# A change to a kernel

A Trainium2 kernel in raw Bass. Each change is traced through the code before it is run; then its result is given, and at the end why.

## The inputs

The reference program's inputs, by name, type and shape:

~~~text
x: float32 [1250, 768]
src: int32 [20000]
dst: int32 [20000]
edge_type_34: int32 [20000]
L0_gnn_W1: float32 [768, 768]
L0_gnn_b1: float32 [768]
L0_gnn_W2: float32 [768, 768]
L0_gnn_b2: float32 [768]
L1_gnn_W_rel: float32 [34, 768, 768]
L1_gnn_W_root: float32 [768, 768]
L1_gnn_b_rgcn: float32 [768]
L1_gnn_W_gcn: float32 [768, 768]
L1_gnn_b_gcn: float32 [768]
L2_gnn_W1: float32 [768, 768]
L2_gnn_att_src1: float32 [768]
L2_gnn_att_dst1: float32 [768]
L2_gnn_b1: float32 [768]
L2_gnn_W2: float32 [768, 768]
L2_gnn_att_src2: float32 [768]
L2_gnn_att_dst2: float32 [768]
L2_gnn_b2: float32 [768]
L3_gnn_W: float32 [768, 768]
L3_gnn_b: float32 [768]
~~~

## The kernel

This version passes the check below. Parts that the changes do not touch are left out, as marked.

~~~python
from contextlib import ExitStack
import concourse.bass as bass
from concourse import mybir
P = 128
F32 = mybir.dt.float32
F32R = mybir.dt.float32r
I32 = mybir.dt.int32
U16 = mybir.dt.uint16
BF16 = mybir.dt.bfloat16
ALU = mybir.AluOpType
ACT = mybir.ActivationFunctionType
AX = mybir.AxisListType
ds = bass.ds
FAR = 1.0e30
# ... lines 15 to 17 left out
QUAD = 4
LAND = 2 * QUAD
PAIRS = LAND // 2
RING = 4
# ... lines 22 to 24 left out
        self.const = sem("pre_const")
        self.zeros = sem("pre_zeros")
        self.rows = sem("pre_rows")
# ... lines 28 to 32 left out
        self.eq_done = sem("pre_eq_done")
        self.recs = sem("pre_recs")
        self.rec_ready = sem("pre_rec_ready")
        self.rec_copy = sem("pre_rec_copy")
        self.chain = sem("pre_chain")
class AdjSems:
    def __init__(self, sem):
        self.self_hot = sem("adj_self_hot")
        self.hot = sem("adj_hot")
        self.mm = sem("adj_mm")
        self.evac = sem("adj_evac")
        self.turned = sem("adj_turned")
        self.copied = sem("adj_copied")
        self.inv = sem("adj_inv")
        self.root = sem("adj_root")
        self.deg_max = sem("adj_deg_max")
        self.deg_turned = sem("adj_deg_turned")
        self.low_ctl = sem("adj_low_ctl")
        self.dinv = sem("adj_dinv")
# ... lines 52 to 62 stand in the diff
        self.got = [sem(f"rel_got{k}") for k in range(RING)]
        self.ready = sem("rel_ready")
        self.wgot = [sem(f"rel_wgot{k}") for k in range(RING)]
        self.copied = sem("rel_copied")
        self.whigh = sem("rel_whigh")
        self.h_back = sem("rel_h_back")
        self.turned = sem("rel_turned")
        self.high = sem("rel_high")
        self.low = sem("rel_low")
        self.mm = sem("rel_mm")
# ... lines 73 to 77 left out
        self.copied = sem("sum_copied")
        self.turned = sem("sum_turned")
        self.high = sem("sum_high")
        self.low = sem("sum_low")
        self.mm = sem("sum_mm")
# ... lines 83 to 86 left out
        self.ofree = sem("sum_ofree")
# ... lines 88 to 92 left out
        self.turned = sem(f"{name}_turned")
# ... lines 94 to 99 left out
        self.chain = sem(f"{name}_chain")
# ... lines 101 to 103 left out
        self.copied, self.turned, self.high, self.low, self.mm, self.ohigh, self.ofree = sems
        self.first, self.last = first, first + tiles
class Aggregation:
    def __init__(self, sem, name, sems, first, tiles, residual, normed, attention):
        self.high, self.low, self.mm, self.ofree = sems
        self.first, self.last = first, first + tiles
# ... lines 110 to 119 left out
def gnn_stack(nc, A, out):
    x, src, dst, rel = A["x"], A["src"], A["dst"], A["edge_type_34"]
    N, D = x.shape
    E = src.shape[0]
    NR = A["L1_gnn_W_rel"].shape[0]
    KB = D // P
    KG = KB // 2
    HF = D // 2
    NT = -(-N // P)
    NP = NT * P
    EC = -(-E // P)
    ECP = -(-(EC + QUAD - 1) // QUAD) * QUAD
    EFULL = E // P
    ELAST = E - EFULL * P
    CH = 2 * NR + (E - 1) // P
    CH = -(-CH // RING) * RING
    RC = CH + 1
    RIN = RC + RING + 1
# ... lines 138 to 140 left out
    x_state = nc.dram_tensor("x_state", (NP, D), F32).ap()
    h_table = nc.dram_tensor("h_table", (NP, D), F32).ap()
    records = nc.dram_tensor("records", (P * RC, 3), I32).ap()
# ... lines 144 to 146 left out
    with ExitStack() as ctx:
        def sb(name, shape, dt):
            return ctx.enter_context(nc.sbuf_tensor(name, shape, dt))
        def sem(name):
            return ctx.enter_context(nc.semaphore(name))
        adj = sb("adj", [P, NT, NP], U16)
        h_act = sb("h_act", [P, NT, D], F32)
        xw = sb("xw", [P, 2, NT, D + 2], F32R)
        w_a = sb("w_a", [P, 2, KB, D], F32R)
        land = sb("land", [P, KB + 4, D], F32)
        w_raw, rows = land[:, 0:KB, :], land[:, KB:KB + 4, :]
        y_ring = land[:, 0:LAND, :]
        agg_w = sb("agg_w", [P, 2, NT, P], F32R)[:]
        h_t = sb("h_t", [P, 2, KB, P], F32R)
        bias = rows[:, 3, :]
        iota_n = sb("iota_n", [P, NP], U16)
        ident = sb("ident", [P, P], F32)
        ones = sb("ones", [P, P], F32)
        ident_bf = sb("ident_bf", [P, P], BF16)
        consts = sb("consts", [P, 3], F32)
# ... lines 167 to 174 stand in the diff
        ctl_quad = sb("ctl_quad", [1, NT + 1], I32)
        ctl_col = sb("ctl_col", [1, NT], I32)
        ctl_low = sb("ctl_low", [1, 1], I32)
        deg = sb("deg", [P, NT], F32)
        dinv = sb("dinv", [P, NT], F32)
        att = sb("att", [P, 2, NT], F32)
        att_two = sb("att_two", [P, 2, 1], F32)
        seg_max = sb("seg_max", [P, 2, NT], F32)
# ... lines 183 to 187 left out
        small = bias[:, 0:8 * n_small].rearrange("p (a n) -> p a n", a=8)
# ... lines 189 to 191 left out
        w_slot = [w_a[:], w_b]
        x_ring = h_act[:, NT - RING:NT, :]
        y_part = xw[:, :, 0:LAND, 0:D]
        h_flat = h_act[:].rearrange("p t d -> p (t d)")
        rows_flat = rows.rearrange("p a d -> p (a d)")
        raw_flat = w_raw.rearrange("p k d -> p (k d)")
# ... lines 198 to 210 stand in the diff
        logit = [rows_flat[:, g * (NP // 2):(g + 1) * (NP // 2)].rearrange("p (s d) -> p s d", d=P) for g in range(2)]
        agg_flat = agg_f.rearrange("p a s d -> p (a s d)")
        low_best = raw_flat[:, 0:NP]
        att_junk = [raw_flat[:, 2 * NP + k * D:2 * NP + (k + 1) * D] for k in range(2)]
        pen = raw_flat[:, NP:NP + NP // 2].bitcast(BF16).rearrange("p (u n) -> p u n", u=2)
        xtile = rows[:, 2, :]
        att_rows = [xtile, bias]
# ... lines 218 to 225 stand in the diff
        stage_b = rows_flat[0:32, 3 * P:6 * P].bitcast(I32).rearrange("p (a n) -> p a n", a=3)
        float_a = rows_flat[:, 6 * P:9 * P].rearrange("p (a n) -> p a n", a=3)
        float_b = rows_flat[0:32, 9 * P:12 * P].rearrange("p (a n) -> p a n", a=3)
        col_up = rows_flat[:, 12 * P:12 * P + ECP]
        col_down = rows_flat[:, 12 * P + ECP:12 * P + 2 * ECP]
        work0 = 54 * P
        work_i = h_flat[:, work0:work0 + ECP].bitcast(I32)
        work_f = h_flat[:, work0 + ECP:work0 + 2 * ECP]
        col_no = h_flat[:, work0 + 2 * ECP:work0 + 3 * ECP]
        before = h_flat[:, work0 + 3 * ECP:work0 + 3 * ECP + P]
        ps = ctx.enter_context(nc.psum_tensor("ps", [P, 8, 512], F32))
        ps_flat = ps[:].rearrange("p b n -> p (b n)")
        turn_bank = (0, 1, 6)
        def turn_out(k):
# ... lines 240 to 245 stand in the diff
            return ap.rearrange("p (h n) -> p h n", h=2)
        LIST = ["L0a", "L0b"] + ["rel"] * NR + ["root", "L1", "L2a", "L2b", "L3"]
        w_no = {n: LIST.index(n) for n in ("L0a", "L0b", "rel", "root", "L1", "L2a", "L2b", "L3")}
        w_land = [sem(f"w_land{h}") for h in range(2)]
        bias_land = sem("bias_land")
        BIAS_ORDER = ("L0a", "L0b", "sum", "L1", "L2a", "L2b", "L3")
        w_high = sem("w_high")
        w_low = sem("w_low")
# ... lines 254 to 260 stand in the diff
        C = AdjSems(sem)
        LN = NormSems(sem)
        STAGES = ("L0a", "L0b", "L1", "L2a", "L2b", "L3")
        t_sems = [sem(f"t_{n}") for n in ("copied", "turned", "high", "low", "mm", "ohigh", "ofree")]
        g_sems = [sem(f"g_{n}") for n in ("high", "low", "mm", "ofree")]
        RESID = ("L0b", "L1", "L2b", "L3")
        T = {n: Transform(t_sems, i * NT, NT) for i, n in enumerate(STAGES)}
        G = {n: Aggregation(sem, "g" + n, g_sems, i * NT, NT, n in RESID, n != "L3", n in ("L2a", "L2b"))
             for i, n in enumerate(STAGES)}
        S = {n: ScoreSems(sem, "s" + n) for n in ("L2a", "L2b")}
        R = RelSems(sem)
# ... lines 272 to 275 left out
        BIAS = {"L0a": "L0_gnn_b1", "L0b": "L0_gnn_b2", "L1": "L1_gnn_b_gcn", "L2a": "L2_gnn_b1", "L2b": "L2_gnn_b2",
                "L3": "L3_gnn_b"}
        DENSE = {"L0a": "L0_gnn_W1", "L0b": "L0_gnn_W2", "root": "L1_gnn_W_root", "L1": "L1_gnn_W_gcn",
                 "L2a": "L2_gnn_W1", "L2b": "L2_gnn_W2", "L3": "L3_gnn_W"}
        BH = NT // 2
        def tile_pairs(eng, body):
            with eng.Fori(0, NT // 2 - 1) as i:
                for u in range(2):
                    body(2 * i + u, u, True, True)
            body(NT - 2, 0, True, False)
            body(NT - 1, 1, False, False)
# ... lines 287 to 289 left out
        def quads(eng, t):
            q0, q1 = bounds(eng, ctl_quad, t, QMAX)
            return q0, q1, eng.value_load(ctl_col[0:1, ds(t, 1)], min_val=0, max_val=EC - 1)
        def column(c0, q, q0, k, last=ECP - 1):
            return nc.s_assert_within(c0 + q * QUAD + k - q0 * QUAD, 0, last,
                                      skip_runtime_bounds_check_because="a tile's quads end within the padded columns")
# ... lines 296 to 299 left out
        def tile_rows(ap, t):
            return ap[:, ds(t, 1), :].rearrange("p a d -> p (a d)")
        def landed(q, k):
            return y_ring[:, ds(q % 2 * QUAD + k, 1), :].rearrange("p a d -> p (a d)")
        def part(a, q, k):
            return y_part[:, a, ds(q % 2 * QUAD + k, 1), :].rearrange("p a d -> p (a d)")
        def score_row(t, which):
# ... lines 307 to 312 stand in the diff
            for a, v in enumerate((src, dst, rel)):
                sp.dma_start(stage_b[0:EFULL - P, a, :], v[P * P:EFULL * P].rearrange("(j i) -> j i", i=P))\
# ... lines 315 to 320 stand in the diff
            sp.dma_start(message_rows[:, EC:ECP, :], zero_rows)\
              .then_inc(x_ready, 16)
# ... lines 323 to 331 stand in the diff
                    half_weights(h, w)
            def bias_row(name, after, count):
                sp.wait_ge(after, count)
                sp.dma_start(bias, A[name].rearrange("(a d) -> a d", a=1).broadcast_to([P, D])).then_inc(bias_land, 16)
            def residual_tiles(n):
                g = G[n]
                if n not in S:
                    sp.wait_ge(T[n].turned, KG * T[n].last)
                    sp.dma_start(x_place(n, 0), x_state[0:P, :]).then_inc(x_land[0], 16)
                def one(t, u, more, _):
# ... lines 342 to 351 left out
                    if n != "L3":
                        sp.dma_start(x_state[ds(t * P, P), :], xtile).then_inc(g.xout, 16)
# ... lines 354 to 356 left out
                        sp.dma_start(out[t * P:N, :], xtile[0:LASTROWS, :]).then_inc(g.xout, 16)
                    if n == "L0b":
                        sp.wait_ge(g.table, 16 * t)
                        sp.wait_ge(g.act, t + 1)
                        sp.dma_start(h_table[ds(t * P, P), :], tile_rows(h_act, t)).then_inc(g.table, 16)
                tile_pairs(sp, one)
# ... lines 363 to 384 stand in the diff
            dense_weights(w_no["rel"], w_rel[0])
            residual_tiles("L0b")
            with sp.Fori(1, NR) as r:
                for h in range(2):
                    sp.wait_ge(w_low, r * 2 + (w_no["rel"] * 2 - 1 + h))
                    sp.dma_start(w_raw[:, 3 * h:3 * h + 3, :],
                                 w_rel[ds(r, 1), 3 * h * P:3 * (h + 1) * P, :].rearrange("a (k p) d -> p (a k) d", p=P))\
                      .then_inc(w_land[h], 16)
# ... lines 393 to 412 left out
            residual_tiles("L1")
# ... lines 414 to 428 left out
            residual_tiles("L3")
        @block.gpsimd
        def _(pool):
# ... lines 432 to 448 left out
            pool.iota(col_down, pattern=[[-1, ECP]], base=ECP, channel_multiplier=0,
                      allow_small_or_imprecise_dtypes=True).then_inc(pre.const, 1)
            pool.wait_ge(pre.const, 11)
            pool.affine_select(out=ident[:], in_=ident[:], compare_op=ALU.not_equal, fill=1.0, base=0,
                               pattern=[[-1, P]], channel_multiplier=1).then_inc(pre.const, 1)
            pool.affine_select(out=before[:], in_=before[:], compare_op=ALU.is_gt, fill=0.0, base=0,
                               pattern=[[1, P]], channel_multiplier=-1).then_inc(pre.const, 1)
            pool.memset(rec_init[:, :, 0:2], 0).then_inc(pre.const, 1)
            pool.iota(rec_init[:, :, 2:3], pattern=[[0, RIN // 2], [P, 2], [1, 1]], base=ECP * P, channel_multiplier=1).then_inc(pre.const, 1)
# ... lines 458 to 479 stand in the diff
            pool.memset(rec_in[:, RC:RIN, 0:2], 0).then_inc(R.addr, 1)
            pool.dma_start(rec_in[:, 0:RC, :], records.rearrange("(p c) w -> p c w", p=P)).then_inc(rec_back, 16)
            pool.wait_ge(rec_back, 16)
            def gather(c, k, copies):
                pool.tensor_copy(gather_at[:, k, :], rec_in[:, ds(c, 1), 0:2].rearrange("p a w -> p (a w)"))\
                    .then_inc(R.addr, 1)
                pool.wait_ge(R.addr, copies)
                pool.sem_inc(turn_taken, 1)
                pool.indirect_dma_start(out=x_ring[:, k, :], out_offset=None, in_=h_table,
                                        in_offset=bass.IndirectOffsetOnAxis(gather_at[:, k, 0:1], 0)).then_inc(R.got[k], 16)
            def gather_weight(k):
                pool.indirect_dma_start(out=w_at[:, k:k + 1], out_offset=None, in_=inv_table,
                                        in_offset=bass.IndirectOffsetOnAxis(gather_at[:, k, 1:2], 0)).then_inc(R.wgot[k], 16)
# ... lines 493 to 533 left out
        def _(act):
            def split_high(n, slot, after, count):
                act.wait_ge(after, count)
                for h in range(2):
                    act.wait_ge(w_land[h], n * 16 + 16)
                    act.activation(w_slot[slot][:, 0, 3 * h:3 * h + 3, :], w_raw[:, 3 * h:3 * h + 3, :], ACT.Copy)\
                       .then_inc(w_high, 1)
# ... lines 541 to 547 left out
            def transform(n):
                s = T[n]
                turn_high(s, s.first, False)
                def one(t, u, more, _):
                    if more:
                        turn_high(s, t + (s.first + 1), True)
                    act.wait_ge(s.mm, KG * t + KG * (s.first + 1))
                    act.activation(halves(tile_rows(xw[:, 0, :, 0:D], t)), acc_out(u), ACT.Copy,
                                   scale=dinv[:, ds(t, 1)] if n not in S else 1.0).then_inc(s.ohigh, 1)
                    if n in S:
                        act.wait_ge(S[n].kept, t + 1)
                        act.wait_ge(S[n].best, 2 * t)
                        for k in range(2):
                            act.activation(pen[:, k, :], adj[:, ds(t, 1), k * (NP // 2):(k + 1) * (NP // 2)]
                                           .rearrange("p a n -> p (a n)"), ACT.Relu,
                                           bias=consts[:, 1:2], scale=-FAR).then_inc(S[n].pen, 1)
                tile_pairs(act, one)
            def root_and_relu(s, t, root):
                if root:
                    act.wait_ge(s.stat, t + 1)
                    act.activation(mv[:, 2:3], mv[:, 1:2], ACT.Sqrt, bias=consts[:, 0:1]).then_inc(s.root, 1)
                act.wait_ge(s.norm, t + 1)
                act.activation(tile_rows(h_act, t), tile_rows(h_act, t), ACT.Relu).then_inc(s.act, 1)
# ... lines 571 to 585 left out
            def agg_gat(n, following):
                g, s = G[n], S[n]
                def weights(t, busy):
                    act.wait_ge(s.row, t + 1)
                    for k in range(2):
                        if busy:
                            act.wait_ge(g.low, 2 * t + (2 * g.first + k - 1))
                        for b in range(BH):
                            ins = act.activation(logit[k][:, b, :], score_row(t, 0), ACT.Identity,
                                                 bias=att_s[:, BH * k + b:BH * k + b + 1])
# ... lines 596 to 599 left out
                    for k in range(2):
                        act.wait_ge(s.mask, 2 * t + (k + 1))
                        if busy:
                            act.wait_ge(g.mm, 2 * t + (2 * g.first + k - 1))
                        act.activation(agg_w[:, 0, BH * k:BH * (k + 1), :], logit[k], ACT.Copy).then_inc(g.high, 1)
                act.wait_ge(s.turned, 1)
                weights(0, False)
                split_high(w_no[following], 0, T[n].mm, KG * T[n].last)
                def one(t, u, more, _):
                    if more:
# ... lines 610 to 630 stand in the diff
            split_high(w_no["rel"], 0, T["L0b"].mm, KG * T["L0b"].last)
            agg_gcn("L0b")
            act.sem_inc(R.yout, 2)
            act.wait_ge(G["L0b"].mm, 2 * G["L0b"].last)
            def rel_split(r, slot, first):
                for p in range(first, first + 2):
                    act.wait_ge(w_land[p // 3], r * 16 + (w_no["rel"] * 16 + 16))
                    act.activation(w_slot[slot][:, 0, p, :], w_raw[:, p, :], ACT.Copy).then_inc(R.whigh, 1)
# ... lines 639 to 649 left out
            with act.Fori(0, NR // 2) as i:
                for u in range(2):
                    r = 2 * i + u
                    c0, c1 = bounds(act, ctl_rel, r, CH)
# ... lines 654 to 691 left out
        def _(dve):
            done = [0]
            def link(ins):
                done[0] += 1
                ins.then_inc(pre.chain, 1)
                dve.wait_ge(pre.chain, done[0])
            def split_low(n, slot):
                at = n if n <= w_no["rel"] else n - NR
                for h in range(2):
                    dve.wait_ge(w_high, at * 2 + (h + 1))
                    w = w_slot[slot]
                    dve.tensor_tensor(w[:, 1, 3 * h:3 * h + 3, :], w_raw[:, 3 * h:3 * h + 3, :],
                                      w[:, 0, 3 * h:3 * h + 3, :].bitcast(F32), ALU.subtract).then_inc(w_low, 1)
# ... lines 705 to 709 left out
            def transform(n):
                s = T[n]
                def copy(t, u):
                    dve.tensor_copy(rows[:, u, :], tile_rows(h_act, t)).then_inc(s.copied, 1)
                copy(0, 0)
                copy(1, 1)
                turn_low(s, s.first)
                if n in S:
                    dve.memset(low_best, 4.0 * FAR).then_inc(S[n].kept, 1)
                    dve.wait_ge(S[n].att_row, 32)
                def one(t, u, more, two):
                    if more:
                        turn_low(s, t + (s.first + 1))
                    if two:
                        dve.wait_ge(s.turned, KG * t + KG * (s.first + 1))
                        copy(t + 2, u)
                    dve.wait_ge(s.ohigh, t + (s.first + 1))
                    ins = dve.scalar_tensor_tensor(
                        halves(tile_rows(xw[:, 1, :, 0:D], t)), acc_out(u), 1.0 if n in S else dinv[:, ds(t, 1)],
                        halves(tile_rows(xw[:, 0, :, 0:D], t).bitcast(F32)), ALU.mult, ALU.subtract)
                    if n in S:
                        dve.wait_ge(S[n].kept, t + 1)
                        dve.sem_inc(turn_taken, 1)
                        for k in range(2):
                            ins = dve.tensor_tensor_reduce(halves(att_junk[k]), acc_out(u), halves(att_rows[k]),
                                                           1.0, 0.0, ALU.mult, ALU.add, att_two[:, k, :])
                    ins.then_inc(s.ofree, 1)
                    if n in S:
                        dve.wait_ge(s.ofree, t + (s.first + 3))
                        dve.tensor_copy(att[:, :, ds(t, 1)], att_two[:]).then_inc(S[n].kept, 1)
                        dve.wait_ge(S[n].kept, t + 2)
                        dve.wait_ge(S[n].best, 2 * t)
                        for k in range(2):
                            at = slice(k * (NP // 2), (k + 1) * (NP // 2))
# ... lines 744 to 751 stand in the diff
                dve.bn_stats(stats[:, 1, :], xtile[:, HF:D]).then_inc(s.chain, 1)
                dve.wait_ge(s.chain, wait_chain + 1)
                dve.sem_inc(turn_taken, 1)
                dve.bn_aggr(mv[:, 0:2], stats[:].rearrange("p a b -> p (a b)")).then_inc(s.stat, 1)
                dve.wait_ge(s.root, t + 1)
                dve.reciprocal(mv[:, 3:4], mv[:, 2:3]).then_inc(s.chain, 1)
                dve.wait_ge(s.chain, wait_chain + 2)
                dve.wait_ge(s.stat, t + 1)
                dve.tensor_scalar(tile_rows(h_act, t), xtile, mv[:, 0:1], mv[:, 3:4], ALU.subtract, ALU.mult)\
                   .then_inc(s.norm, 1)
            def finish(n, t, u):
                g = G[n]
                dve.wait_ge(g.mm, 2 * t + 2 * (g.first + 1))
                scale = dinv[:, ds(t, 1)]
                if n in S:
                    dve.reciprocal(mv[:, 4:5], ps[:, 3 + 2 * u, HF:HF + 1]).then_inc(g.chain, 1)
                    dve.wait_ge(g.chain, (3 * t if n in RESID else t) + 1)
                    scale = mv[:, 4:5]
                ins = dve.scalar_tensor_tensor(halves(tile_rows(h_act, t)), acc_out(u), scale, halves(bias),
# ... lines 771 to 803 left out
            def agg_gat(n, following):
# ... lines 805 to 834 left out
                dve.wait_ge(bias_land, 16 * (BIAS_ORDER.index(n) + 1))
                def one(t, u, more, two):
                    if more:
                        weights(t + 1, two)
                    finish(n, t, u)
                tile_pairs(dve, one)
            dve.wait_ge(pre.const, 16)
            dve.tensor_copy(ident_bf[:], ident[:]).then_inc(pre.floats, 1)
            dve.wait_ge(pre.rows, 48)
# ... lines 844 to 849 stand in the diff
            link(dve.tensor_copy(work_i, edge[:, 1, :]))
            link(dve.tensor_scalar(work_i, work_i, 7, None, ALU.arith_shift_right))
            link(dve.tensor_copy(work_f, work_i))
            tile_of = work_f.unsqueeze(1).broadcast_to([P, NT, ECP])
            link(dve.tensor_tensor(eq_tile, tile_of, col_no[:, 0:NT].unsqueeze(2).broadcast_to([P, NT, ECP]), ALU.is_equal))
            for k, cols in enumerate((col_up, col_down)):
                link(dve.tensor_tensor(eq_work, eq_tile, cols.unsqueeze(1).broadcast_to([P, NT, ECP]), ALU.mult))
                ins = dve.tensor_reduce(small[:, 0, NT * k:NT * (k + 1)], eq_work, AX.X, ALU.max)
# ... lines 858 to 915 left out
            dve.tensor_copy(lane_f, lane_i)
            link(dve.tensor_copy(chunk_f, chunk_i))
            link(dve.scalar_tensor_tensor(lane_f, lane_f, float(RC), chunk_f, ALU.mult, ALU.add))
            link(dve.tensor_scalar(chunk_f, edge[:, 2, :], 0.0, consts[:, 2:3], ALU.is_lt, ALU.mult))
            dve.tensor_tensor(rec_out[:, :, 0], lane_f, chunk_f, ALU.add)
            dve.tensor_scalar(rec_out[:, :, 1], edge[:, 0, :], 0.0, None, ALU.max)
# ... lines 922 to 962 stand in the diff
            transform("L0b")
            split_low(w_no["rel"], 0)
            agg_gcn("L0b")
            def quad_columns():
                q_first, q_base, q_delta = att[0:1, 0, :], att[0:1, 1, :], seg_max[0:1, 0, :]
                dve.wait_ge(R.addr, 1)
# ... lines 969 to 990 left out
            def rel_split(r, slot, first):
                w = w_slot[slot]
                for p in range(first, first + 2):
                    dve.wait_ge(R.whigh, r * KB + (p + 1 - KB))
                    ins = dve.tensor_tensor(w[:, 1, p, :], w_raw[:, p, :], w[:, 0, p, :].bitcast(F32), ALU.subtract)
# ... lines 996 to 1062 left out
        def _(pe):
# ... lines 1064 to 1068 left out
            def products(s, t, g, w, acc, stop):
                pe.wait_ge(s.low, KG * t + (g + 1))
                for k in (2 * g, 2 * g + 1):
                    for a, b in ((0, 0), (0, 1), (1, 0)):
                        for h in range(2):
                            ins = pe.matmul(acc(h), h_t[:, a, k, :], w[:, b, k, h * HF:(h + 1) * HF],
                                            start=(k == 0 and a == 0 and b == 0),
                                            stop=(stop and k == KB - 1 and a == 1), skip_group_check=True)
                ins.then_inc(s.mm, 1)
            def transform(n):
                s = T[n]
                pe.wait_ge(w_low, 2 * (w_no[n] + 1))
                pe.wait_ge(s.copied, s.first + 1)
                turn(s, rows[:, 0, :])
                def one(t, u, more, _):
                    for g in range(KG):
                        if g == 0:
                            pe.wait_ge(s.ofree, t + (s.first + 1))
                        products(s, t + s.first, g, w_a, lambda h: ps[:, 2 + 2 * u + h, 0:HF], True)
                        if g == 0 and more:
                            pe.wait_ge(s.copied, t + (s.first + 2))
                            pe.wait_ge(s.low, KG * t + KG * (s.first + 1))
                            turn(s, rows[:, 1 - u, :])
                tile_pairs(pe, one)
            def aggregate(n):
# ... lines 1094 to 1110 left out
                def one(t, u, more, _):
                    if gat and more:
                        rows_of_scores(t + 1)
                    for k in range(2):
# ... lines 1115 to 1117 left out
                        def block_products(b, parts):
                            for a, c in parts:
                                first, last = b == 0 and a == 0 and c == 0, b == NT - 1 and (gat and a == 1 or not gat and c == 1)
                                for h in range(2):
                                    wide = HF + (2 if gat and h == 1 else 0)
                                    ins = pe.matmul(ps[:, 2 + 2 * u + h, 0:wide], agg_w[:, a, b, :],
                                                    xw[:, c, b, h * HF:h * HF + wide], start=first, stop=last,
                                                    skip_group_check=True)
                            return ins
                        blocks = range(BH * k, BH * (k + 1))
                        if gat:
                            for b in blocks:
                                ins = block_products(b, ((0, 0), (0, 1), (1, 0)))
                        else:
# ... lines 1132 to 1135 left out
                            for b in blocks[1:]:
                                ins = block_products(b, ((0, 0), (0, 1)))
# ... lines 1138 to 1141 left out
            for a in range(3):
                pe.transpose(ps[:, 0, a * P:(a + 1) * P], float_a[:, a, :], ident[:])
                ins = pe.transpose(ps[:, 1, a * 32:(a + 1) * 32], float_b[:, a, :], ident[0:32, 0:32])
            ins.then_inc(pre.pe_step, 1)
            pe.wait_ge(pre.dve_step, 1)
            pe.transpose(ps[0:2 * NT, 2, 0:P], small[:, 0, 0:2 * NT], ident[:]).then_inc(pre.pe_step, 1)
            pe.wait_ge(pre.dve_step, 2)
            pe.matmul(ps[0:1, 3, 0:2 * NT], small[0:2 * NT, 1, 0:1], ident[0:2 * NT, 0:2 * NT], start=True, stop=True)\
              .then_inc(pre.pe_step, 1)
            pe.wait_ge(pre.dve_step, 3)
            own = small[:, 3, 0:NR]
# ... lines 1153 to 1184 stand in the diff
            def rel_acc(c):
                return lambda h: ps[:, ds(c % 2 * 2 + (2 + h), 1), 0:HF]
            pe.wait_ge(R.copied, 1)
            turn(R, rows[:, 0, :])
            with pe.Fori(0, NR // 2) as i:
                for u in range(2):
                    r = 2 * i + u
                    pe.wait_ge(w_low, r * 2 + 2 * (w_no["rel"] + 1))
                    pe.sem_inc(turn_taken, 1)
                    c0, c1 = bounds(pe, ctl_rel, r, CH)
# ... lines 1195 to 1251 left out
~~~

## The check

Each version is built for the chip and then run in the instruction-level simulator with its race detector on. The run must end, and the outputs must be finite and agree with the reference within bounds. A version can fail by a data race, a semaphore race, a deadlock, NaN or inf, wrong values, a read of memory that it has not written, or a refusal by the build. The simulator fills memory that was never written with NaN and refuses most reads of bytes that still belong to an earlier tile.

## Change 1, to the kernel above

~~~diff
--- before.py
+++ after.py
@@ -52,11 +52,13 @@
         self.chain = sem("adj_chain")
 class NormSems:
     def __init__(self, sem):
-        self.stat = sem("ln0_stat")
+        self.chain = sem("ln0_chain")
+        self.read = sem("ln0_read")
         self.root = sem("ln0_root")
-        self.norm = sem("ln0_norm")
+        self.rstd = sem("ln0_rstd")
+        self.x = sem("ln0_x")
         self.act = sem("ln0_act")
-        self.chain = sem("ln0_chain")
+        self.raw = sem("ln0_raw")
 class RelSems:
     def __init__(self, sem):
         self.addr = sem("rel_addr")
@@ -167,8 +169,8 @@
         node_of = sb("node_of", [P, NT], F32)
         edge = sb("edge", [P, 3, ECP], F32)
         rec_out = sb("rec_out", [P, ECP, 4], I32)
-        rec_stage = sb("rec_stage", [P, 4, 4], I32)
-        gather_at, scatter_at = rec_stage[:, :, 0:2], rec_stage[:, :, 2:3]
+        rec_stage = sb("rec_stage", [P, 8, 4], I32)
+        gather_at, scatter_at = rec_stage[:, 0:RING, 0:2], rec_stage[:, 0:RING, 2:3]
         w_at = sb("w_at", [P, RING], F32)
         ctl_rel = sb("ctl_rel", [1, NR + 2], I32)
         ctl_half = sb("ctl_half", [1, 2], I32)
@@ -198,13 +200,17 @@
         n_eq = NR * ECP
         QMAX = NT * (ECP // QUAD)
         rec_in = rows_flat[:, D:D + 3 * RIN].bitcast(I32).rearrange("p (c w) -> p c w", w=3)
-        rec_init = raw_flat[:, n_eq // 2:n_eq // 2 + 3 * RIN].bitcast(I32).rearrange("p (c w) -> p c w", w=3)
+        adj_flat = adj[:].rearrange("p s d -> p (s d)")
+        rec_init = adj_flat[:, n_eq:n_eq + 6 * RIN].bitcast(I32).rearrange("p (c w) -> p c w", w=3)
+        x_at = -(-(n_eq + 6 * RIN) // 64) * 64
+        x_in = adj_flat[:, x_at:x_at + 4 * D].bitcast(F32).rearrange("p (u d) -> p u d", u=2)
+        x_mean, x_dev, x_rstd, x_shift = att[:, 0, :], att[:, 1, :], seg_max[:, 0, :], seg_max[:, 1, :]
         run_count = h_flat[:, 0:n_eq]
-        eq_rel = raw_flat[:, 0:n_eq // 2].bitcast(BF16)
+        eq_rel = adj_flat[:, 0:n_eq].bitcast(BF16)
         eq_tile = h_flat[:, 0:NT * ECP].rearrange("p (t j) -> p t j", t=NT)
         eq_work = h_flat[:, NT * ECP:2 * NT * ECP].rearrange("p (t j) -> p t j", t=NT)
         ohw = P + NP + NR
-        oh = h_flat[:, n_eq:n_eq + ohw].bitcast(BF16).rearrange("p (u n) -> p u n", u=2)
+        oh = raw_flat[:, 0:2 * ohw].bitcast(BF16).rearrange("p (u n) -> p u n", u=QUAD)
         quad_col = rec_out[0:1, :, :].rearrange("p c w -> p (c w)")[:, 0:QMAX]
         quad_acc, quad_step = rows[0:1, 2, 0:QMAX], rows[0:1, 3, 0:QMAX]
         adj_t = rows_flat[:, 0:NP]
@@ -218,8 +224,8 @@
         def x_place(n, u):
             return xtile if n in ("L2a", "L2b") else rows[:, u, :]
         def x_count(n, t, u):
-            return t * 8 + (16 - 8 * u + ("", "L0b", "L1", "L3").index(n) * 8 * NT)
-        self_hot = rows_flat[:, NP:NP + (NP + NR) // 2].bitcast(BF16)
+            return t * 8 + (16 - 8 * u + (1 + ("L0b", "L1", "L3").index(n)) * 8 * NT)
+        zeros = rows_flat[:, NP:NP + 256].bitcast(BF16)
         diag = rows_flat[:, NP:NP + 2 * P]
         zero_rows = agg_flat[:, 0:3 * D].rearrange("p (r d) -> p r d", d=D)
         stage_a = rows_flat[:, 0:3 * P].bitcast(I32).rearrange("p (a n) -> p a n", a=3)
@@ -240,6 +246,18 @@
             return ps[:, turn_bank[k // 2], (k % 2) * P:(k % 2 + 1) * P]
         def turn_group(g):
             return ps[:, turn_bank[g], 0:2 * P]
+        first_bank = (5, 6, 3)
+        def first_turn(k):
+            if k // 2 == 1:
+                return ps[:, 4 + k, HF:HF + P]
+            return ps[:, first_bank[k // 2], (2 * P if k < 2 else 0) + (k % 2) * P:(2 * P if k < 2 else 0) + (k % 2 + 1) * P]
+        def first_group(g):
+            if g == 1:
+                return ps[:, 6:8, HF:HF + P]
+            at = 2 * P if g == 0 else 0
+            return ps[:, first_bank[g], at:at + 2 * P].rearrange("p (k n) -> p k n", k=2)
+        first_acc = ps[:, 6:8, 0:HF]
+        turn_blocks = ((4, 0, 4), (5, 4, 6), (3, 6, NT))
         def acc_out(u):
             return ps[:, 2 + 2 * u:4 + 2 * u, 0:HF]
         def halves(ap):
@@ -254,7 +272,7 @@
         pre = EdgeSems(sem)
         x_land = [sem(f"x_land{u}") for u in range(2)]
         x_ready = sem("x_ready")
-        rec_slot = [sem(f"rec_slot{k}") for k in range(4)]
+        rec_set = [sem(f"rec_set{u}") for u in range(2)]
         rec_back = sem("rec_back")
         inv_store = sem("inv_store")
         turn_taken = sem("turn_taken")
@@ -307,6 +325,9 @@
             return ps_flat[:, ds(t % 2 * (6 * 512) + which * 512, P)]
         @block.sync
         def _(sp):
+            def half_weights(h, w):
+                sp.dma_start(w_raw[:, 3 * h:3 * h + 3, :], w[3 * h * P:3 * (h + 1) * P, :].rearrange("(k p) d -> p k d", p=P))\
+                  .then_inc(w_land[h], 16)
             for a, v in enumerate((src, dst, rel)):
                 sp.dma_start(stage_a[:, a, :], v[0:P * P].rearrange("(j i) -> j i", i=P)).then_inc(pre.rows, 16)
             sp.wait_ge(pre.pads, 1)
@@ -315,6 +336,8 @@
                   .then_inc(pre.rows2, 16)
                 sp.dma_start(stage_b[EFULL - P:EFULL - P + 1, a, 0:ELAST], v[EFULL * P:E].rearrange("(j i) -> j i", j=1))\
                   .then_inc(pre.rows2, 16)
+            for h in range(2):
+                half_weights(h, A[DENSE["L0a"]])
             sp.dma_start(x_state[0:N, :], x).then_inc(x_ready, 16)
             sp.wait_ge(pre.zeros, 1)
             sp.dma_start(x_state[N:NP, :], zero_rows[0:NP - N, 0, :]).then_inc(x_ready, 16)
@@ -323,9 +346,6 @@
             sp.dma_start(message_rows[ELAST:P, EC - 1:EC, :], zero_rows[ELAST:P, 0:1, :]).then_inc(x_ready, 16)
             sp.wait_ge(pre.const, 16)
             sp.dma_start(records.rearrange("(p c) w -> p c w", p=P), rec_init[:, 0:RC, :]).then_inc(pre.recs, 16)
-            def half_weights(h, w):
-                sp.dma_start(w_raw[:, 3 * h:3 * h + 3, :], w[3 * h * P:3 * (h + 1) * P, :].rearrange("(k p) d -> p k d", p=P))\
-                  .then_inc(w_land[h], 16)
             def dense_weights(n, w):
                 for h in range(2):
                     sp.wait_ge(w_low, 2 * n - 1 + h)
@@ -363,22 +383,18 @@
                 sp.wait_ge(g.xout, 16 * NT)
                 if n == "L0b":
                     sp.wait_ge(g.table, 16 * NT)
-            sp.wait_ge(pre.eq_done, 1)
-            sp.wait_ge(pre.recs, 16)
-            for h in range(2):
-                half_weights(h, A[DENSE["L0a"]])
+            sp.wait_ge(x_ready, 16 * 4)
+            for t in range(NT):
+                if t >= 2:
+                    sp.wait_ge(LN.read, t - 1)
+                sp.dma_start(x_in[:, t % 2, :], x_state[t * P:(t + 1) * P, :]).then_inc(x_land[t % 2], 16)
+            sp.wait_ge(pre.rec_ready, 1)
+            sp.dma_start(h_act[:], x_state.rearrange("(t p) d -> p t d", p=P)).then_inc(LN.x, 16)
             sp.wait_ge(C.inv, NT)
             sp.dma_start(inv_table.rearrange("(t p r) a -> p t (r a)", p=P, r=NR), inv_cnt).then_inc(inv_store, 16)
-            sp.wait_ge(x_ready, 16 * 4)
-            sp.wait_ge(C.turned, NT)
-            for u in range(2):
-                sp.dma_start(rows[:, 1 + u, :], x_state[u * P:(u + 1) * P, :]).then_inc(x_land[u], 16)
-            with sp.Fori(1, NT // 2) as i:
-                for u in range(2):
-                    sp.wait_ge(LN.norm, 2 * i + (u - 1))
-                    sp.dma_start(rows[:, 1 + u, :], x_state[ds(i * (2 * P) + u * P, P), :]).then_inc(x_land[u], 16)
             sp.wait_ge(inv_store, 16)
             bias_row(BIAS["L0a"], C.dinv, 1)
+            sp.wait_ge(C.evac, NT)
             dense_weights(w_no["L0b"], A[DENSE["L0b"]])
             bias_row(BIAS["L0b"], G["L0a"].ofree, G["L0a"].last + 2)
             w_rel = A["L1_gnn_W_rel"]
@@ -458,22 +474,23 @@
             pool.iota(rec_out[:, :, 3:4], pattern=[[P, ECP], [1, 1]], base=0, channel_multiplier=1).then_inc(pre.const, 1)
             pool.wait_ge(pre.recs, 16)
             pool.wait_ge(pre.rec_ready, 1)
-            def put(j, k, turn):
-                pool.wait_ge(rec_slot[k], 16 * turn)
+            def put(j, u, n, turn):
+                pool.wait_ge(rec_set[u], 64 * turn)
                 pool.sem_inc(turn_taken, 1)
-                pool.tensor_copy(rec_stage[:, k, :], rec_out[:, ds(j, 1), :].rearrange("p a w -> p (a w)"))\
-                    .then_inc(pre.rec_copy, 1)
-                pool.wait_ge(pre.rec_copy, j + 1)
+                pool.tensor_copy(rec_stage[:, 4 * u:4 * u + n, :], rec_out[:, ds(j, n), :]).then_inc(pre.rec_copy, 1)
+                pool.wait_ge(pre.rec_copy, 2 * turn + (u + 1))
                 pool.sem_inc(turn_taken, 1)
-                pool.indirect_dma_start(out=records, out_offset=bass.IndirectOffsetOnAxis(rec_stage[:, k, 0:1], 0),
-                                        in_=rec_stage[:, k, 1:4], in_offset=None).then_inc(rec_slot[k], 16)
-            with pool.Fori(0, (EC - 1) // 4) as i:
-                for k in range(4):
-                    put(4 * i + k, k, i)
-            for j in range((EC - 1) // 4 * 4, EC):
-                put(j, j % 4, j // 4)
-            for k in range(4):
-                pool.wait_ge(rec_slot[k], 16 * len(range(k, EC, 4)))
+                for k in range(4 * u, 4 * u + n):
+                    pool.indirect_dma_start(out=records, out_offset=bass.IndirectOffsetOnAxis(rec_stage[:, k, 0:1], 0),
+                                            in_=rec_stage[:, k, 1:4], in_offset=None).then_inc(rec_set[u], 16)
+            eights, rest = EC // 8, EC % 8
+            with pool.Fori(0, eights) as i:
+                for u in range(2):
+                    put(8 * i + 4 * u, u, 4, i)
+            for u, n in enumerate((min(rest, 4), rest - min(rest, 4))):
+                if n:
+                    put(8 * eights + 4 * u, u, n, eights)
+                pool.wait_ge(rec_set[u], 64 * eights + 16 * n)
             pool.wait_ge(inv_store, 16)
             pool.wait_ge(G["L0b"].table, 16 * NT)
             pool.wait_ge(G["L0b"].xout, 16 * NT)
@@ -610,21 +627,61 @@
                         weights(t + 1, True)
                     root_and_relu(g, t, n in RESID)
                 tile_pairs(act, one)
+            split_high(w_no["L0a"], 0, pre.const, 16)
+            for t in range(NT):
+                xt = x_in[:, t % 2, :]
+                act.wait_ge(x_land[t % 2], 16 * (t // 2 + 1))
+                act.activation(xw[:, 0, 0, 0:D], xt, ACT.Copy, scale=-1.0 / D, accum_out=x_mean[:, t:t + 1]).then_inc(LN.chain, 1)
+                act.wait_ge(LN.chain, t + 1)
+                act.activation(xw[:, 0, 1, 0:D], xt, ACT.Square, bias=x_mean[:, t:t + 1], accum_out=x_dev[:, t:t + 1])\
+                   .then_inc(LN.read, 1)
+            act.wait_ge(LN.read, NT)
+            act.activation(x_rstd, x_dev, ACT.Sqrt, bias=consts[:, 0:1], scale=1.0 / D).then_inc(LN.root, 1)
+            F = T["L0a"]
+            def evacuate(t):
+                q1 = act.value_load(ctl_quad[0:1, ds(t + 1, 1)], min_val=0, max_val=QMAX)
+                act.wait_ge(C.mm, q1 * QUAD + QUAD)
+                act.wait_ge(C.turned, 3 * t)
+                act.activation(adj_t, ps_flat[:, 0:NP], ACT.Copy, accum_out=deg[:, ds(t, 1)]).then_inc(C.evac, 1)
+            def first_relu(t):
+                act.activation(tile_rows(h_act, t), tile_rows(h_act, t), ACT.Relu, bias=x_shift[:, ds(t, 1)],
+                               scale=x_rstd[:, ds(t, 1)]).then_inc(LN.act, 1)
+            def first_high(t, busy):
+                for g in range(KG):
+                    act.wait_ge(F.turned, KG * t + (g + 1))
+                    if busy:
+                        act.wait_ge(F.mm, KG * t + (g + 1 - KG))
+                    act.activation(h_t[:, 0, 2 * g:2 * g + 2, :], first_group(g), ACT.Copy).then_inc(F.high, 1)
+            def raw_out(t):
+                act.wait_ge(F.mm, KG * t + KG)
+                act.activation(halves(tile_rows(h_act, t)), first_acc, ACT.Copy).then_inc(LN.raw, 1)
+            def turned_out(t):
+                for k, (bank, b0, b1) in enumerate(turn_blocks):
+                    act.wait_ge(C.turned, 3 * t + (k + 1))
+                    act.activation(adj[:, b0:b1, ds(t * P, P)], ps[:, bank, 0:(b1 - b0) * P].rearrange("p (s d) -> p s d", d=P),
+                                   ACT.Copy).then_inc(C.copied, 1)
             act.wait_ge(pre.tile_ctl, 2)
-            act.wait_ge(pre.const, 16)
-            with act.Fori(0, NT) as t:
-                q1 = act.value_load(ctl_quad[0:1, ds(t + 1, 1)], min_val=0, max_val=QMAX)
-                act.wait_ge(C.mm, q1 * QUAD + 2)
-                act.wait_ge(C.turned, t)
-                act.activation(adj_t, ps_flat[:, 0:NP], ACT.Copy, accum_out=deg[:, ds(t, 1)]).then_inc(C.evac, 1)
-                act.wait_ge(C.turned, t + 1)
-                act.activation(adj[:, :, ds(t * P, P)], ps_flat[:, 3 * 512:3 * 512 + NP].rearrange("p (s d) -> p s d", d=P),
-                               ACT.Copy).then_inc(C.copied, 1)
+            evacuate(0)
+            act.wait_ge(LN.x, 16)
+            act.wait_ge(LN.rstd, 1)
+            first_relu(0)
+            first_high(0, False)
+            act.wait_ge(pre.recs, 16)
+            turned_out(0)
+            for t in range(1, NT):
+                first_relu(t)
+            with act.Fori(1, NT) as t:
+                evacuate(t)
+                first_high(t, True)
+                raw_out(t - 1)
+                turned_out(t)
+            raw_out(NT - 1)
             act.wait_ge(C.evac, NT)
             act.activation(small[:, 7, 0:NT], deg[:], ACT.Sqrt).then_inc(C.root, 1)
-            split_high(w_no["L0a"], 0, C.evac, NT)
-            tile_pairs(act, lambda t, u, more, _: root_and_relu(LN, t, True))
-            transform("L0a")
+            act.wait_ge(C.dinv, 1)
+            with act.Fori(0, NT) as t:
+                act.activation(tile_rows(xw[:, 0, :, 0:D], t), tile_rows(h_act, t), ACT.Copy, scale=dinv[:, ds(t, 1)])\
+                   .then_inc(F.ohigh, 1)
             split_high(w_no["L0b"], 0, T["L0a"].mm, KG * T["L0a"].last)
             agg_gcn("L0a")
             transform("L0b")
@@ -744,8 +801,6 @@
                             dve.wait_ge(S[n].pen, 2 * t + (k + 1))
                             dve.scalar_tensor_tensor(low_best[:, at], pen[:, k, :], att_s[:, ds(t, 1)], low_best[:, at],
                                                      ALU.subtract, ALU.min).then_inc(S[n].best, 1)
-                if n == STAGES[0]:
-                    dve.sem_inc(s.ofree, 2)
                 tile_pairs(dve, one)
             def normalize(s, t, xtile, wait_chain):
                 dve.bn_stats(stats[:, 0, :], xtile[:, 0:HF])
@@ -844,6 +899,7 @@
             dve.tensor_copy(float_a, stage_a).then_inc(pre.floats, 1)
             dve.wait_ge(pre.rows2, 96)
             dve.tensor_copy(float_b, stage_b).then_inc(pre.floats, 1)
+            split_low(w_no["L0a"], 0)
             dve.wait_ge(pre.pe_step, 1)
             dve.tensor_copy(edge[:, :, 0:P], ps[:, 0, 0:3 * P].rearrange("p (a n) -> p a n", a=3))
             link(dve.tensor_copy(edge[:, :, P:ECP], ps[:, 1, 0:96].rearrange("p (a n) -> p a n", a=3)))
@@ -922,41 +978,53 @@
             link(dve.scalar_tensor_tensor(work_f, edge[:, 1, :], float(NR), edge[:, 2, :], ALU.mult, ALU.add))
             dve.tensor_scalar(rec_out[:, :, 2], work_f, 0.0, None, ALU.max).then_inc(pre.rec_ready, 1)
             dve.wait_ge(pre.rec_ready, 1)
-            link(dve.memset(self_hot[:, NP:NP + NR], 0.0))
+            dve.memset(zeros, 0.0).then_inc(C.self_hot, 1)
+            dve.wait_ge(LN.root, 1)
+            link(dve.reciprocal(x_rstd, x_rstd))
+            dve.tensor_tensor(x_shift, x_mean, x_rstd, ALU.mult).then_inc(LN.rstd, 1)
+            F = T["L0a"]
             with dve.Fori(0, NT) as t:
-                dve.wait_ge(C.turned, t)
-                dve.tensor_scalar(self_hot[:, 0:NP], iota_n[:], node_of[:, ds(t, 1)], None, ALU.is_equal)\
-                   .then_inc(C.self_hot, 1)
                 q0, q1, c0 = quads(dve, t)
                 with dve.Fori(q0, q1) as q:
-                    for k in range(QUAD):
+                    def source(k):
                         j = column(c0, q, q0, k)
-                        o = oh[:, k % 2]
-                        dve.wait_ge(C.mm, q * QUAD + (k + 1))
-                        dve.tensor_scalar(o[:, 0:P], iota_n[:, ds(t * P, P)], edge[:, 1, ds(j, 1)], None, ALU.is_equal)
-                        dve.tensor_scalar(o[:, P:P + NP], iota_n[:], edge[:, 0, ds(j, 1)], None, ALU.is_equal)
-                        dve.tensor_scalar(o[:, P + NP:ohw], iota_n[:, 0:NR], edge[:, 2, ds(j, 1)], None, ALU.is_equal)\
-                           .then_inc(C.hot, 1)
+                        return dve.tensor_scalar(oh[:, k, P:P + NP], iota_n[:], edge[:, 0, ds(j, 1)], None, ALU.is_equal)
+                    j = column(c0, q, q0, 0, ECP - QUAD)
+                    dve.wait_ge(C.mm, q * QUAD + 1)
+                    source(0)
+                    dve.wait_ge(C.mm, q * QUAD + QUAD)
+                    dve.tensor_tensor(oh[:, :, 0:P], iota_n[:, ds(t * P, P)].unsqueeze(1).broadcast_to([P, QUAD, P]),
+                                      edge[:, 1, ds(j, QUAD)].unsqueeze(2).broadcast_to([P, QUAD, P]), ALU.is_equal)
+                    dve.tensor_tensor(oh[:, :, P + NP:ohw], iota_n[:, 0:NR].unsqueeze(1).broadcast_to([P, QUAD, NR]),
+                                      edge[:, 2, ds(j, QUAD)].unsqueeze(2).broadcast_to([P, QUAD, NR]), ALU.is_equal)\
+                       .then_inc(C.hot, 1)
+                    for k in range(1, QUAD):
+                        source(k).then_inc(C.hot, 1)
+                dve.wait_ge(LN.act, t + 1)
+                dve.wait_ge(F.turned, KG * t)
+                dve.tensor_copy(rows[:, 2, :], tile_rows(h_act, t)).then_inc(F.copied, 1)
                 dve.wait_ge(C.evac, t + 1)
                 inv = tile_rows(inv_cnt, t)
                 dve.tensor_scalar(inv, ps_flat[:, NP:NP + NR], 1.0, None, ALU.max).then_inc(C.chain, 1)
                 dve.wait_ge(C.chain, t + 1)
                 dve.sem_inc(turn_taken, 1)
                 dve.reciprocal(inv, inv).then_inc(C.inv, 1)
+                for g in range(KG):
+                    dve.wait_ge(F.high, KG * t + (g + 1))
+                    dve.tensor_tensor(h_t[:, 1, 2 * g:2 * g + 2, :], first_group(g), h_t[:, 0, 2 * g:2 * g + 2, :].bitcast(F32),
+                                      ALU.subtract).then_inc(F.low, 1)
             dve.wait_ge(C.root, 1)
             dve.tensor_reduce(small[:, 6, 0:1], deg[:], AX.X, ALU.max).then_inc(C.deg_max, 1)
+            dve.reciprocal(dinv[:], small[:, 7, 0:NT]).then_inc(C.dinv, 1)
             dve.wait_ge(C.deg_turned, 1)
             dve.tensor_reduce(small[0:1, 5, 0:1], ps[0:1, 7, 0:P], AX.X, ALU.max).then_inc(C.deg_max, 1)
             dve.wait_ge(C.deg_max, 2)
             dve.tensor_scalar(ctl_low[:], small[0:1, 5, 0:1], float(HIGH_EXACT), None, ALU.is_gt).then_inc(C.low_ctl, 1)
-            dve.reciprocal(dinv[:], small[:, 7, 0:NT]).then_inc(C.dinv, 1)
-            split_low(w_no["L0a"], 0)
-            def first_norm(t, u, more, _):
-                dve.wait_ge(x_land[u], x_count("", t, u))
-                normalize(LN, t, rows[:, 1 + u, :], 2 * t)
-            tile_pairs(dve, first_norm)
-            dve.wait_ge(LN.act, NT)
-            transform("L0a")
+            dve.sem_inc(F.ofree, 2)
+            with dve.Fori(0, NT) as t:
+                dve.wait_ge(F.ohigh, t + 1)
+                dve.scalar_tensor_tensor(tile_rows(xw[:, 1, :, 0:D], t), tile_rows(h_act, t), dinv[:, ds(t, 1)],
+                                         tile_rows(xw[:, 0, :, 0:D], t).bitcast(F32), ALU.mult, ALU.subtract).then_inc(F.ofree, 1)
             split_low(w_no["L0b"], 0)
             agg_gcn("L0a")
             dve.wait_ge(G["L0a"].act, NT)
@@ -1153,32 +1221,52 @@
             pe.matmul(ps[:, 4, 0:NR], before[:], own, start=True, stop=True, skip_group_check=True)
             pe.matmul(ps[:, 4, 64:64 + NR], ones[:], own, start=True, stop=True, skip_group_check=True).then_inc(pre.pe_step, 1)
             cuts = [(0, 512), (512, 1024), (1024, NP + NR)]
+            F = T["L0a"]
             pe.wait_ge(pre.rec_ready, 1)
-            pe.sem_inc(C.mm, 2)
-            with pe.Fori(0, NT) as t:
-                pe.wait_ge(C.self_hot, t + 1)
+            pe.wait_ge(C.self_hot, 1)
+            pe.sem_inc(C.mm, QUAD)
+            def first_products(t):
+                pe.wait_ge(LN.raw, t)
+                for g in range(KG):
+                    products(F, t, g, w_a, lambda h: ps[:, 6 + h, 0:HF], True)
+            def count_tile(t, first):
                 pe.wait_ge(C.evac, t)
                 pe.wait_ge(C.inv, t)
                 for lo, hi in cuts:
-                    pe.matmul(ps_flat[:, lo:hi], ident_bf[:], self_hot[:, lo:hi], start=True, stop=False, skip_group_check=True)
-                pe.sem_inc(turn_taken, 1)
+                    pe.matmul(ps_flat[:, lo:hi], ident_bf[:], zeros[:, 0:hi - lo], start=True, stop=False, skip_group_check=True)
+                pe.matmul(ps_flat[:, ds(t * P, P)], ident_bf[:], ident_bf[:], start=False, stop=False, skip_group_check=True)
                 q0, q1 = bounds(pe, ctl_quad, t, QMAX)
                 with pe.Fori(q0, q1) as q:
                     for k in range(QUAD):
                         pe.wait_ge(C.hot, q * QUAD + (k + 1))
                         for lo, hi in cuts:
-                            ins = pe.matmul(ps_flat[:, lo:hi], oh[:, k % 2, 0:P], oh[:, k % 2, P + lo:P + hi],
+                            ins = pe.matmul(ps_flat[:, lo:hi], oh[:, k, 0:P], oh[:, k, P + lo:P + hi],
                                             start=False, stop=True, skip_group_check=True)
                         ins.then_inc(C.mm, 1)
+                pe.wait_ge(F.copied, t + 1)
+                pe.wait_ge(F.low, KG * t)
+                pe.wait_ge(C.copied, 3 * t)
+                for g in range(KG):
+                    for k in (2 * g, 2 * g + 1):
+                        ins = pe.transpose(first_turn(k), rows[:, 2, k * P:(k + 1) * P], ident[:])
+                    ins.then_inc(F.turned, 1)
+                if not first:
+                    first_products(t - 1)
                 pe.wait_ge(C.evac, t + 1)
-                pe.wait_ge(C.copied, t)
-                for b in range(NT):
-                    ins = pe.transpose(ps_flat[:, 3 * 512 + b * P:3 * 512 + (b + 1) * P], adj_t[:, b * P:(b + 1) * P], ident[:])
-                ins.then_inc(C.turned, 1)
-            pe.wait_ge(C.copied, NT)
+                for k, (bank, b0, b1) in enumerate(turn_blocks):
+                    if bank == first_bank[2]:
+                        pe.wait_ge(F.low, KG * t + KG)
+                    for b in range(b0, b1):
+                        ins = pe.transpose(ps[:, bank, (b - b0) * P:(b - b0 + 1) * P], adj_t[:, b * P:(b + 1) * P], ident[:])
+                    ins.then_inc(C.turned, 1)
+            count_tile(0, True)
+            with pe.Fori(1, NT) as t:
+                count_tile(t, False)
+            first_products(NT - 1)
+            pe.wait_ge(C.copied, 3 * NT)
+            pe.wait_ge(LN.raw, NT)
             pe.wait_ge(C.deg_max, 1)
             pe.transpose(ps[0:1, 7, 0:P], small[:, 6, 0:1], ident[:]).then_inc(C.deg_turned, 1)
-            transform("L0a")
             aggregate("L0a")
             transform("L0b")
             aggregate("L0b")
~~~

### Trace

1. The diff in order, as facts.
   - `NormSems`: new counters `chain`, `read`, `root`, `rstd`, `x`, `act`, `raw`.
   - `rec_stage` grows from 4 to 8 slots; `rec_set[2]` replaces `rec_slot[4]`.
   - Views: `rec_init`, `x_in` and `eq_rel` move into `adj`, `oh` (four deep) into `w_raw`. `zeros` is at `rows_flat[NP:NP+256]`. `x_mean`, `x_dev`, `x_rstd`, `x_shift` lie in `att`/`seg_max`.
   - PSUM: `first_turn`, `first_group` and `first_acc` use banks 5, 6, 7, 3; `turn_blocks` use 4, 5, 3.
   - SP: L0a weights are loaded early, x streams through `x_in`, then all of `h_act`. `bias_row` still waits `C.dinv`; the L0b weights gain a `C.evac` wait.
   - Pool: record scatters go in sets of four.
   - ACT: statistics, `evacuate`, `first_relu`, `first_high`, `raw_out`, `turned_out`, then a dinv scaling.
   - DVE: `split_low` is early, the quad loop is batched, the low halves are interleaved, and `C.dinv` moves ahead of the `deg_turned` wait.
   - PE: `count_tile` interleaves L0a products with adjacency counting.

2. Sizes. KB = 6 fits `w_raw[:, 3*h:3*h+3]` over two halves, so D = 768, HF = 384, KG = 3. `turn_blocks` ends at NT in bank 3 with six blocks before it, so NT is at most 10; `cuts` needs NP above 1024 and NT is even by `tile_pairs`, so NT = 10, NP = 1280. `zeros` covers columns 1280..1535, just below `rows[:, 2, :]` at 1536, and above `adj_t` at 0..1279. No overlap. Its widest use is 512 bf16 columns, exactly its length.

3. Quad loop. Does `oh` get overwritten while PE reads it? `C.mm` starts at 4. At q = 0 the waits 1 and 4 pass. At q = 1, `source(0)` waits 5, one quad member done, which frees slot 0; the wait of 8 means four done, freeing all slots. At q = 7 the waits are 29 and 32, meaning 25 and 28 done. `C.hot` is incremented on the last of the batched compares, then for k = 1, 2, 3: four per quad, matching `q * QUAD + (k + 1)`. `evacuate` waits `q1*4+4`, all of the tile's products. Closed.

4. x streaming. Slot reuse at t = 2 waits `LN.read` 1, at t = 9 waits 8; ACT's wait is 16 at t = 0 and 80 at t = 9. Total per slot is 80 = 8·NT, which agrees with the changed `x_count` base. The mean is negative through `scale=-1.0/D`, so `Square` with that bias gives the deviation, and `x_shift` = −mean·rstd is the right bias. `x_rstd` is ordered by `LN.root` and `LN.rstd`. Closed.

5. Deadlock of the four-way interleave? Tile 0: PE counts, ACT evacuates, relu raises `LN.act` 1, DVE copies (`F.copied` 1), PE turns (`F.turned` 3), ACT writes high, DVE low (`F.low` 3), PE enters bank 3, ACT copies out three blocks. Tile 1: `C.evac` 1 and `C.inv` 1 pass; after `F.turned` reaches 6, `first_products(0)` needs `F.low` 1..3, present. ACT's `first_high(1, True)` waits `F.mm` 1, 2, 3, which those products supply. `raw_out(0)` waits `F.mm` 3; `first_products(1)` waits `LN.raw` 1. At t = 9 the same offsets hold, and the tail `first_products(9)` meets `raw_out(9)` at 30. No cycle.

6. Scatter sets. A full set gives 64 on `rec_set[u]`, the next use waits 64·turn, and `rec_copy` counts 2·turn + u + 1. No partial count is used. Closed.

7. PSUM banks. Group 1 of `first_group` is `ps[:, 6:8, HF:HF + P]`; the accumulator is columns 0:HF of the same banks 6 and 7. Can PE write those banks while ACT reads group 1? At t = 1 PE has raised `F.turned` to 5 and beyond, then runs `first_products(0)`. ACT's g = 1 copy waits `F.turned` 5 and `F.mm` 2. `F.mm` 2 is two of three product groups; the third writes banks 6 and 7 and waits only for `F.low` 3, long satisfied. So the third group's matmuls and the ACT read of the same banks are not ordered. The columns are disjoint, but the Trainium skill's PSUM page says a TensorE write with a ScalarE or VectorE access of one bank and quadrant is a collision even at disjoint columns. This stays open as a hazard; it repeats for every t from 1 to 9.

8. Similar in bank 5: the adjacency transposes go to columns 0:256 after only `C.evac`, while DVE may still read `first_group(0)` at 256:512 there. The only wait on `F.low` covers bank 3. Also open.

9. The moved `C.dinv`. What did it protect? `small = bias[:, 0:8 * n_small]`, and `bias` is `rows[:, 3, :]`. SP does `bias_row(BIAS["L0a"], C.dinv, 1)`, a DMA over all of `bias`. Formerly DVE raised `C.dinv` after waiting `C.deg_turned`, writing `small[0:1, 5, 0:1]`, waiting `C.deg_max` 2 and reading it into `ctl_low`. Every use of `small` came before.

10. Now the order is: reduce into `small[:, 6, 0:1]` (`C.deg_max` 1), reciprocal of `small[:, 7]` (`C.dinv` 1), then wait `C.deg_turned`, write `small[0:1, 5, 0:1]`, and read it. PE's `pe.transpose(ps[0:1, 7, 0:P], small[:, 6, 0:1], ident[:])` waits `C.deg_max` 1.

11. Does another SP wait cover this? Before `bias_row` SP waits `C.inv` NT and `inv_store` 16, both behind the last tile and both independent of `deg_turned`. The added `C.evac` NT comes after the bias DMA and is older than `C.root` anyway. So once `C.dinv` is 1 the DMA writes `bias` while PE reads `small[:, 6]` and DVE writes and reads `small[0:1, 5]`. No semaphore from `deg_turned` or `low_ctl` reaches SP first. The DMA is short of nothing else, and it spans more than two microseconds, by the skill's DMA page, so the overlap is likely in time too. If the bias data landed before the compare, `ctl_low` could be decided by a bias value.

12. Other moved reads. `w_raw` under `oh`: the L0a halves were read by DVE's `split_low`, ahead of its `oh` writes, and by ACT before `w_high`. L0b's load waits `C.evac` NT, after the last `oh` use. `turned_out(0)` writes `adj` after `pre.recs`, and `x_in` is read earlier on ACT. `h_act` is loaded after `rec_ready`. These close.

13. Forecast. The counters and arithmetic look sound, so a hang or a plain arithmetic error is unlikely. The two PSUM overlaps, possible on many schedules, and the unordered DMA over `small`, present on every schedule in the ordering sense, are the same class. The expected first report is a data race, most firmly between the L0a bias DMA and the degree-maximum accesses in `small`, unless a bank conflict is met earlier.

Verdict before the run: it fails with a data race (chance of passing: 7 in 100).

### Result

The version failed with a data race.

~~~text
PsumBankConflict: PSUM bank conflict (core 0): Activation READ(ps) and the earlier PE WRITE(ps) both use PSUM bank 5, partitions 0-31, and nothing orders them: the earlier instruction is PE instruction #182 and engine Activation is only synchronized with PE instructions through #172.
Prior Instruction I-6126 :  PE Matmult out=[dt.float32@ps_set+2688:[[4096, 128], [1, 128]]] in=[dt.float32@ident_set:[[128, 128], [1, 128]], dt.float32@land_set+5248:[[7680, 128], [1, 128]]] start_tensor_calc=True stop_tensor_calc=True is_transpose=True tile_size=(128, 128) tile_position=(0, 0)  update:S[adj_turned]++1
Current Instruction I-1035 : ACT Activation wait:S[t_turned]>=1 out=[dt.float32r@h_t_set:[[1536, 128], [1, 256]]] in=[dt.float32@ps_set+2816:[[4096, 128], [1, 256]], 0, 1, 0] func=ActivationFunctionType.Copy  update:S[t_high]++1
~~~

## Trying a fix

Step 8 found this bank 5 fault. The message's PE write at 2688 is block 5's adjacency transpose; Activation's read at 2816 is `first_group(0)`. Its `t_turned` wait of 1 makes it tile 0. PE must wait until `F.low` shows both readers done.

~~~diff
--- before.py
+++ after.py
@@ -394,5 +394,5 @@
             sp.dma_start(inv_table.rearrange("(t p r) a -> p t (r a)", p=P, r=NR), inv_cnt).then_inc(inv_store, 16)
             sp.wait_ge(inv_store, 16)
-            bias_row(BIAS["L0a"], C.dinv, 1)
+            bias_row(BIAS["L0a"], C.low_ctl, 1)
             sp.wait_ge(C.evac, NT)
             dense_weights(w_no["L0b"], A[DENSE["L0b"]])
@@ -651,5 +651,5 @@
                     act.wait_ge(F.turned, KG * t + (g + 1))
                     if busy:
-                        act.wait_ge(F.mm, KG * t + (g + 1 - KG))
+                        act.wait_ge(F.mm, KG * t + (1 - KG if g == 0 else 0))
                     act.activation(h_t[:, 0, 2 * g:2 * g + 2, :], first_group(g), ACT.Copy).then_inc(F.high, 1)
             def raw_out(t):
@@ -674,4 +674,5 @@
                 evacuate(t)
                 first_high(t, True)
+                act.wait_ge(F.low, KG * t + 2)
                 raw_out(t - 1)
                 turned_out(t)
@@ -1255,6 +1256,6 @@
                 pe.wait_ge(C.evac, t + 1)
                 for k, (bank, b0, b1) in enumerate(turn_blocks):
-                    if bank == first_bank[2]:
-                        pe.wait_ge(F.low, KG * t + KG)
+                    if bank in first_bank:
+                        pe.wait_ge(F.low, KG * t + (first_bank.index(bank) + 1))
                     for b in range(b0, b1):
                         ins = pe.transpose(ps[:, bank, (b - b0) * P:(b - b0 + 1) * P], adj_t[:, b * P:(b + 1) * P], ident[:])
~~~

Bank 5 now waits for `F.low` 3t+1, bank 3 still for 3t+3. Groups 1 and 2 wait for all products of the previous tile, `raw_out` waits for the group 1 low read in banks 6 and 7, and the bias load waits for `C.low_ctl`, after the last use of `small`. Every new wait counts work that does not depend on anything its waiter issues behind that wait, so no cycle is expected. Aliases in left-out lines remain the main risk. Chance of passing: 77 in 100.

The patched version passed the check.

The run confirms that the patched version passes in the simulator; it was not run on a chip. The bank 5 wait cures the reported fault. The hunks for banks 6 and 7 and for the bias load were not tested alone, so the run proves none of them separately. The patch gives up the overlap of ACT's group 1 copy with the previous tile's last product group, and the bias load before the degree test.

## Why change 1 failed

The deciding rule is bank granularity. The message applies it, and the Trainium skill's PSUM page states it: a TensorE write and a ScalarE read of one bank and quadrant collide even at disjoint columns.

Before the change the first feature turns came only after PE's wait for `C.copied` at NT, so no adjacency transpose could meet a read of them.

A chip would be harmed whenever the two accesses overlap in time: the page reports wrong reads and `PSUM_COLLISION`.

The trace in hindsight. The forecast was right. Its first-ranked cause was not the reported one: step 13 put the race "most firmly between the L0a bias DMA and the degree-maximum accesses"; the run stopped at the place step 8 found, which step 13 allowed for with "unless a bank conflict is met earlier". Step 8 named only the DVE reader; the reported one is ACT's copy.

Step 13 also called the PSUM overlaps "possible on many schedules"; the bank 5 pair is unordered on every schedule, since all that PE waits for from ACT before that write, `evacuate` through `C.evac` and `first_relu` through `LN.act` and `F.copied` included, is issued ahead of the read, and the read does not wait for the write.

Step 1 lists `chain`, `root` and `act` among the new counters of `NormSems`; all three stood there before, and only `read`, `rstd`, `x` and `raw` are new, while `stat` and `norm` are gone. Nothing later in the trace rests on that.

Step 2's "`cuts` needs NP above 1024" is false: it needs NP + NR above 1024, which alone does not exclude NT = 8. The message's strides do bear out KB = 6 and D = 768.

Step 7's overlap in banks 6 and 7 and the bias race of steps 9 to 11 were never reported by a run; the patched version orders both, the latter through `C.low_ctl`. The trace did not name a third pair in banks 6 and 7, ACT's read in `raw_out(t - 1)` against DVE's low read of `first_group(1)`, which the patch orders with its `F.low` wait of `KG * t + 2`. Step 11's "likely in time too" was a guess.

To carry over. When a change packs operands of two interleaved pipelines into free columns of one PSUM bank, check for every bank, not just one, that any two accesses by different engines among TensorE, ScalarE and VectorE which share a 32-partition quadrant of it are ordered one way or the other, whatever the columns, two reads included.
